# A change to a kernel

A Trainium2 kernel in raw Bass. Each change is traced through the code before it is run; then its result is given, and at the end why.

## The inputs

The reference program's inputs, by name, type and shape:

~~~text
x: float32 [1, 128, 256]
ctx_1024: float32 [1, 12544, 256]
mask_SxS2_ik0: int32 [128, 12544]
mask_BxSxS2_ff0: float32 [1, 128, 12544]
L0_xattn_W: float32 [256, 512]
L0_xattn_b: float32 [256]
L0_attn_ln_g: float32 [256]
L0_attn_ln_b: float32 [256]
L0_attn_W_qkv: float32 [256, 768]
L0_attn_b_qkv: float32 [768]
L0_attn_W_gate: float32 [256, 256]
L0_attn_b_gate: float32 [256]
L0_attn_W_proj: float32 [256, 256]
L0_attn_b_proj: float32 [256]
L0_ffn_Wg: float32 [8, 256]
L0_ffn_W1: float32 [8, 704, 256]
L0_ffn_W2: float32 [8, 704, 256]
L0_ffn_W3: float32 [8, 256, 704]
L1_xattn_w_sim: float32 [768]
L1_xattn_b_sim: float32 [1]
L1_xattn_W_qv: float32 [1024, 256]
L1_xattn_b_qv: float32 [256]
L1_attn_Wk: float32 [256, 256]
L1_attn_Wq: float32 [256, 256]
L1_attn_Wv: float32 [256, 256]
L1_attn_Wu: float32 [256, 256]
L1_attn_kln_w: float32 [16]
L1_attn_kln_b: float32 [16]
L1_attn_qln_w: float32 [16]
L1_attn_qln_b: float32 [16]
L1_ffn_ln_gamma: float32 [256]
L1_ffn_ln_beta: float32 [256]
L1_ffn_fc1_q: int32 [256, 1024]
L1_ffn_fc1_scales: float32 [2, 1024]
L1_ffn_fc1_bias: float32 [1024]
L1_ffn_fc2_q: int32 [1024, 256]
L1_ffn_fc2_scales: float32 [8, 256]
L1_ffn_fc2_bias: float32 [256]
L2_xattn_Wq: float32 [256, 256]
L2_xattn_bq: float32 [256]
L2_xattn_Wk: float32 [256, 256]
L2_xattn_bk: float32 [256]
L2_xattn_Wv: float32 [256, 256]
L2_xattn_bv: float32 [256]
L2_xattn_Wo: float32 [256, 256]
L2_xattn_bo: float32 [256]
L2_attn_Wq: float32 [256, 256]
L2_attn_Wk: float32 [256, 256]
L2_attn_Wv: float32 [256, 256]
L2_attn_Wo: float32 [256, 256]
L2_ffn_gate_w: float32 [8, 256]
L2_ffn_expert_bias: float32 [8]
L2_ffn_w_up: float32 [8, 1024, 256]
L2_ffn_w_down: float32 [8, 256, 1024]
L3_xattn_Wq: float32 [256, 256]
L3_xattn_Wk: float32 [256, 256]
L3_xattn_Wv: float32 [256, 256]
L3_xattn_Wo: float32 [256, 256]
L3_attn_q: float32 [256]
L3_attn_k: float32 [256]
L3_attn_log_decay: float32 [16]
L3_attn_norm_weight: float32 [256]
L3_attn_o_w: float32 [256, 256]
L3_ffn_gate_w: float32 [8, 256]
L3_ffn_wi_gate: float32 [8, 1024, 256]
L3_ffn_wi_up: float32 [8, 1024, 256]
L3_ffn_wo: float32 [8, 256, 1024]
~~~

## The kernel

This version passes the check below. Parts that the changes do not touch are left out, as marked.

~~~python
from contextlib import ExitStack
import numpy as np
import concourse.bass as bass
import concourse.mybir as mybir
F32 = mybir.dt.float32
F32R = mybir.dt.float32r
I32 = mybir.dt.int32
ALU = mybir.AluOpType
ACT = mybir.ActivationFunctionType
X = mybir.AxisListType.X
P = 128
D = 256
KD = D // P
# ... lines 14 to 17 left out
NK = 12544
TK = 112
HC = 896
CH = 2 * HC
NC = NK // CH
TC = CH // TK
TH = HC // TK
BANK = 512
# ... lines 26 to 29 left out
LAYERS = ["L0x", "L0a", "L0f", "L1x", "L1a", "L1f", "L2x", "L2a", "L2f", "L3x", "L3a", "L3f"]
FF = {"L0f": 704, "L2f": 1024, "L3f": 1024}
GATED = ("L0f", "L3f")
PACKS = {
    "L0x": dict(w1=512, w2=512, b=256),
    "L0a": dict(qkv=1536, gate=512, proj=512, ln_g=256, ln_b=256, b_qkv=768, b_gate=256, b_out=256),
    "L0f": dict(gate=16),
    "L1x": dict(w_qv=2048, w_sim=768, b_sim=1, b_out=256),
    "L1a": dict(qkv=1536, proj=512, ln_w=512, ln_b=512),
    "L1f": dict(ln_g=256, ln_b=256, b1=1024, b2=256),
    "L2x": dict(wq=512, wk=512, wv=512, proj=512, bq=256, bk=2, bv=256, b_out=256),
    "L2a": dict(qkv=1536, proj=512),
# ... lines 42 to 46 left out
CONSTS = dict(ident=128, causal=128, causal_bias=128, steps=128, head=8, part=2, before=64)
NORM = {"dve": ["var", "xn", "xT"], "pool": ["rstd"], "pe": ["xnT"], "act": []}
NORM2 = {"dve": ["var2", "x2", "x2T"], "pool": ["rstd2"], "pe": ["x2T_ps"], "act": []}
TAIL = {"dve": ["o", "oT"], "pool": [], "pe": ["oT_ps", "out"], "act": []}
def stage_lists(layers):
# ... lines 52 to 55 left out
    for layer in layers:
# ... lines 57 to 67 left out
        elif layer == "L1a":
# ... lines 69 to 81 left out
        elif layer in ("L2x", "L3x"):
# ... lines 83 to 90 left out
        add(layer, dve=["end"])
    return lists
TB = CH // P
PAIRS = NC * NP
# ... lines 95 to 102 left out
def projected(m, i):
    c, j = divmod(m, NP)
    if c + 1 >= NC or i >= len(PROJECTED[j]):
# ... lines 106 to 131 left out
def build(nc, a, layers=LAYERS):
    ctx = ExitStack()
    with ctx:
        def sb(name, shape, dt=F32):
            return ctx.enter_context(nc.sbuf_tensor(name, shape, dt))
        def sem(name):
            return ctx.enter_context(nc.semaphore(name))
        S4 = ctx.enter_context(nc.psum_tensor("S4", [P, 4, BANK], F32))
        T2 = ctx.enter_context(nc.psum_tensor("T2", [P, 2, BANK], F32))
        O2 = ctx.enter_context(nc.psum_tensor("O2", [P, 2, BANK], F32))
        S4f = S4[:, :, :].rearrange("p b n -> p (b n)")
# ... lines 143 to 145 left out
        xT = sb("xT", [P, KD, P])
        x2T = sb("x2T", [P, KD, P])
# ... lines 148 to 179 left out
        def ring(u):
            b = UNIT_AT[u] % RING
            return T2[:, b] if b < 2 else O2[:, 0]
# ... lines 183 to 195 left out
        C = {}
# ... lines 197 to 199 left out
        ident = C["ident"]
        def pk(layer, name, k=None):
# ... lines 202 to 223 left out
        parts4 = sb("parts", [P, NC, 2, KD])
# ... lines 225 to 228 left out
        STAGES = stage_lists(layers)
# ... lines 230 to 243 left out
        def packed(eng, layer):
            eng.wait_ge(pack_in[LAYERS.index(layer) % 2], 16 * (layers.index(layer) // 2 + 1))
        L = {}
        def sems(layer, *names):
            L[layer] = {n: sem(f"{layer}_{n}") for n in names}
        for layer in layers:
            if layer == "L0x":
                sems(layer, "ctx_in0", "ctx_in1", "ctx_in2", "summed")
# ... lines 252 to 265 left out
        def _(sp):
            def load_pack(layer):
                n = layers.index(layer)
                if n >= 2:
                    need(sp, "dve", f"{layers[n - 2]}.end")
# ... lines 271 to 275 left out
            for layer in layers[:2]:
# ... lines 277 to 280 left out
            def load_up(layer, e, b):
                m = KD * (2 if layer in GATED else 1) * FF[layer]
                sp.dma_start(fb[:, b, 0:m], a[f"up_{layer}"][bass.ds(e, 1)].rearrange(
                    "a p n -> p (a n)")).then_inc(L[layer][f"up_in{b}"], 16)
            def load_down(layer, e, b):
                F = FF[layer]
                m = KD * (2 if layer in GATED else 1) * F
                sp.dma_start(fb[0:F // E, b, m:m + E * D], a[f"down_{layer}"][bass.ds(e, 1)].rearrange(
                    "a p n -> p (a n)")).then_inc(L[layer][f"down_in{b}"], 16)
# ... lines 290 to 293 left out
            def load_quantised(layer):
                for b in range(2):
                    sp.dma_start(fb[:, b, 0:2048].bitcast(I32), a[f"fc{b + 1}_q"]).then_inc(L[layer]["q_in"], 16)
                    sp.dma_start(fb[:, b, 2048:4096], a[f"fc{b + 1}_scales"]).then_inc(L[layer]["q_in"], 16)
            for i, layer in enumerate(layers):
                prev = layers[i - 1] if i else None
                if layer == "L0x":
                    s = L[layer]
                    bufs = [ctx_in[:, :, :, :].rearrange("p h k n -> p (h k n)"),
                            sc[:, 0:2, :].rearrange("p a n -> p (a n)"), arena[:, 0:KD * CH]]
                    for c in range(NC):
                        if c >= 3:
                            sp.wait_ge(s["summed"], c - 2)
# ... lines 307 to 310 left out
                elif layer == "L1x":
                    s = L[layer]
# ... lines 313 to 322 left out
                    with sp.Fori(1, NC // 2) as n:
# ... lines 324 to 326 left out
                    for q in range(2):
                        sp.wait_ge(s["s_ready"], 2 * NC - 5 + q)
                        load_half(2 * NC - 2 + q, q)
# ... lines 330 to 334 left out
                    with sp.Fori(1, NC) as c:
# ... lines 336 to 338 left out
                elif layer in ("L2x", "L3x"):
                    s = L[layer]
                    def load_mask(c):
                        dst = mask_in.bitcast(I32) if layer == "L2x" else mask_in
                        sp.dma_start(dst, a[f"mask_{layer}"][c]).then_inc(s["mask_in"], 16)
                    for half in range(2):
                        load_ctx(s[f"ctx_in{half}"], half, half)
                    if prev:
                        need(sp, "dve", f"{prev}.end")
                    load_mask(0)
                    if i + 1 < len(layers):
                        load_pack(layers[i + 1])
                    def load_keys(c, hf):
                        sp.wait_ge(s["t_dve"], emptied(("K", c, hf, KEY_UNITS - 1)))
                        if c:
                            sp.wait_ge(s["s_ready"], 2 * (NP * (c - 1) + NP // 2 * (hf + 1)))
                        for r in range(KEY_COPIES):
                            sp.dma_start(keys4[r::KEY_COPIES, hf * HH // 2:(hf + 1) * HH // 2, :].bitcast(F32),
                                         keys_hl[:, r % 2, :].bitcast(F32)).then_inc(s[f"keys_in{hf}"], 16)
                    def load_next_ctx(c, half):
                        if c + 1 >= NC:
                            return
                        sp.wait_ge(s["t_ready"], UNIT_AT["K", c, 1, 2 * half + 1] + 1)
                        load_ctx(s[f"ctx_in{half}"], 2 * c + 2 + half, half)
                    for c in range(NC):
                        if c:
                            sp.wait_ge(s["mask_taken"], c)
                            load_mask(c)
                        load_keys(c, 0)
                        load_next_ctx(c, 0)
                        load_keys(c, 1)
                        load_next_ctx(c, 1)
                elif layer == "L1f" and i == 0:
                    load_quantised(layer)
                elif layer in FF:
                    s = L[layer]
                    per = 2 if layer in GATED else 1
                    if i == 0:
                        load_first(layer)
                    with sp.Fori(1, E // 2) as n:
                        for b in range(2):
                            sp.wait_ge(s["g_ready"], 2 * per * n + per * (b - 1))
                            load_up(layer, 2 * n + b, b)
                            sp.wait_ge(s["y_ready"], 2 * n + (b - 1))
                            load_down(layer, 2 * n + b, b)
                if i + 1 < len(layers) and (layers[i + 1] in FF or layers[i + 1] == "L1f"):
                    if prev:
                        need(sp, "dve", f"{prev}.end")
                    (load_first if layers[i + 1] in FF else load_quantised)(layers[i + 1])
                if i + 2 < len(layers) and layers[i + 1] not in ("L2x", "L3x"):
                    load_pack(layers[i + 2])
            need(sp, "dve", f"{layers[-1]}.end")
            sp.dma_start(a["out"], x[:, :]).then_inc(stored, 16)
            sp.wait_ge(stored, 16)
        @block.gpsimd
        def _(pool):
            def power(layer, stage, of, t, out):
                need(pool, "dve", f"{layer}.{of}")
                done("pool", nc.gpsimd.tensor_tensor(out, t, minus_half[:, 0:t.shape[1]], ALU.pow), f"{layer}.{stage}")
            nc.gpsimd.memset(minus_half[:, :], -0.5).then_inc(filled, 1)
            pool.wait_ge(filled, 1)
            for layer in layers:
                power(layer, "rstd", "var", mv[:, 1:2], rstd)
                if layer in ("L0a", "L1f"):
                    power(layer, "rstd2", "var2", mv[:, 1:2], rstd)
                elif layer == "L1a":
                    power(layer, "rstd2", "var2", head_a, head_b)
                elif layer == "L3a":
                    power(layer, "rstd2", "var2", mv[:, 1:2], rstd)
                elif layer == "L2f":
                    power(layer, "rstd3", "var3", mv[:, 1:2], rstd)
                elif layer == "L1x":
                    need(pool, "dve", f"{layer}.max")
                    done("pool", nc.gpsimd.partition_all_reduce(gmax, row_max, P, bass.bass_isa.ReduceOp.max),
                         f"{layer}.gmax")
        @block.tensor
        def _(pe):
            mm = nc.tensor.matmul
            def transposes(out, src, n, w=P):
                for t in range(n):
                    last = nc.tensor.transpose(out[0:w, t * P:(t + 1) * P], src[:, t * w:(t + 1) * w], ident)
                return last
            def product(out, lhsT, rhs, n=KD):
# ... lines 422 to 442 stand in the diff
                for b in range(4):
                    last = mm(S4[:, b], stat[:, b // 2, :], rhs[:, 4 * b:4 * b + 4, :], start=True, stop=True)
                return last
            def cross(layer):
                s = L[layer]
                wq, wk, wv = (pk(layer, n, KD) for n in ("wq", "wk", "wv"))
                def bank_free(u):
                    if UNIT_AT[u] >= RING:
                        v = UNITS[UNIT_AT[u] - RING]
                        pe.wait_ge(s[f"t_{emptied_by(v)}"], emptied(v))
                def key_unit(c, hf, nb):
                    u = ("K", c, hf, nb)
                    pe.wait_ge(s[f"ctx_in{nb // 2}"], 16 * (c + 1))
                    bank_free(u)
                    for k in range(KD):
                        last = mm(ring(u)[:, 0:HC // 2], wk[:, k, hf * P:(hf + 1) * P],
                                  ctx_in[:, nb // 2, k, (nb % 2) * (HC // 2):(nb % 2 + 1) * (HC // 2)],
                                  start=(k == 0), stop=(k == KD - 1))
                    last.then_inc(s["t_ready"], 1)
                def value_unit(c, b):
                    u = ("V", c, b)
                    pe.wait_ge(s[f"ctx_in{(2 * b + 1) // (TB // 2)}"], 16 * (c + 1))
                    bank_free(u)
                    for t in (2 * b, 2 * b + 1):
                        half, at = divmod(t, TB // 2)
                        for k in range(KD):
                            last = mm(ring(u)[:, (t % 2) * D:(t % 2 + 1) * D], ctx_in[:, half, k, at * P:(at + 1) * P],
                                      wv[:, k, :], start=(k == 0), stop=(k == KD - 1))
                    last.then_inc(s["t_ready"], 1)
                def scores(m, half):
                    c, j = divmod(m, NP)
                    if half == 0 and j % (NP // 2) == 0:
                        pe.wait_ge(s[f"keys_in{j // (NP // 2)}"], KEY_COPIES * 16 * (c + 1))
                    if m or half:
                        pe.wait_ge(s["s_taken"], 4 * m + 2 * half)
                    for n0, n1 in ((0, BANK), (BANK, HC)):
                        for i in range(2):
                            own = slice(HR * i, HR * (i + 1))
                            last = mm(S4f[:, i * 2 * BANK + n0:i * 2 * BANK + n1], q4[own, j, :],
                                      keys4[own, j, half * HC + n0:half * HC + n1], start=True, stop=True)
                    last.then_inc(s["s_ready"], 1)
                def turn(m, g):
                    u = ("T", m, g)
                    if g == 0:
                        pe.wait_ge(s["p_ready"], 2 * m + 1)
                    if 4 * g < TB <= 4 * g + 3:
                        pe.wait_ge(s["p_ready"], 2 * m + 2)
                    bank_free(u)
                    for t in range(4):
                        i, b = divmod(4 * g + t, TB)
                        last = nc.tensor.transpose(ring(u)[:, t * P:(t + 1) * P],
                                                   weights_of(2 * m + i)[:, b * P:(b + 1) * P], ident)
                    last.then_inc(s["t_ready"], 1)
                def multiply(m):
                    c, j = divmod(m, NP)
                    if j == 0:
                        pe.wait_ge(s["t_dve"], emptied(("V", c, VALUE_UNITS - 1)))
                    if m % 2 == 0 and m:
                        pe.wait_ge(s["o_taken"], m // 2)
                    pe.wait_ge(s["t_dve"], emptied(("T", m, TURNS - 1)))
                    pe.wait_ge(s["t_act"], emptied(("T", m, TURNS - 2)))
                    for t in range(2 * TB):
                        i, b = divmod(t, TB)
                        g = t % 4
                        at = (2 * (m % 2) + i) * P
                        last = mm(O2[32 * g:32 * g + 32, 1, at:at + P], vv[:, c % 2, b, j * 32:(j + 1) * 32],
                                  pT2[:, t * P:(t + 1) * P], start=(b < 4), stop=(b >= TB - 4))
                    last.then_inc(s["pv_done"], 1)
                def turn_quad(quad):
                    u = ("O", quad)
                    pe.wait_ge(s["o_taken"], quad + 1)
                    bank_free(u)
                    transposes(ring(u), o_sb, 4).then_inc(s["t_ready"], 1)
                need(pe, "dve", f"{layer}.xT")
                for nb in range(KEY_UNITS):
                    key_unit(0, 0, nb)
                done("pe", product(O2[:, 1, 0:D], xT, wq), f"{layer}.q_ps")
                need(pe, "dve", f"{layer}.q")
                for half in range(2):
                    last = transposes(S4[:, half], work[:, BANK * (half + 1):BANK * (half + 2)], 4)
                done("pe", last, f"{layer}.qT_ps")
                for b in range(VALUE_UNITS):
                    value_unit(0, b)
                need(pe, "dve", f"{layer}.q4")
                for half in range(2):
                    scores(0, half)
                    for nb in (2 * half, 2 * half + 1):
                        key_unit(0, 1, nb)
                def project(m, i):
                    u = projected(m, i)
                    if u:
                        (key_unit if u[0] == "K" else value_unit)(*u[1:])
                for m in range(PAIRS):
                    turn(m, 0)
                    turn(m, 1)
                    if m + 1 < PAIRS:
                        scores(m + 1, 0)
                    turn(m, 2)
                    turn(m, 3)
                    project(m, 0)
                    turn(m, 4)
                    if quad_turned(m) is not None:
                        turn_quad(quad_turned(m))
                    if m + 1 < PAIRS:
                        scores(m + 1, 1)
                    for g in range(5, TURNS):
                        turn(m, g)
# ... lines 550 to 556 stand in the diff
                m = KD * F
                per = 2 if layer in GATED else 1
                def down(e, b, n):
                    w = fb[0:F // E, b, per * m:][:, 0:E * D].rearrange("p (t n) -> p t n", t=E)
                    pe.wait_ge(s[f"down_in{b}"], 16 * n + 16)
                    pe.wait_ge(s["t_dve"], e + 1)
                    pe.wait_ge(s["t_act"], e + 1)
                    for t in range(E):
                        last = mm(O2[:, b, 0:D], hidT[0:F // E, t, :], w[:, t, :], start=(t == 0), stop=(t == E - 1))
                    last.then_inc(s["y_ready"], 1)
                def expert(e, b, n, first=False):
                    pe.wait_ge(s[f"up_in{b}"], 16 * n + 16)
                    for j in range(per):
                        w = fb[:, b, j * m:(j + 1) * m].rearrange("p (k n) -> p k n", k=KD)
                        for i in range(2):
                            last = product(S4[:, 2 * j + i, 0:F // 2], xT, w[:, :, i * F // 2:(i + 1) * F // 2])
                        last.then_inc(s["g_ready"], 1)
                    if not first:
                        down(e - 1, 1 - b, n - (1 - b))
                    pe.wait_ge(s["h_ready"], e + 1)
                    for j in range(2):
                        last = transposes(T2[:, j], hid[:, j * F // 2:(j + 1) * F // 2], 4, F // E)
                        last.then_inc(s["t_ready"], 1)
                expert(0, 0, 0, True)
                expert(1, 1, 0)
                with pe.Fori(1, E // 2) as n:
                    for b in range(2):
                        expert(2 * n + b, b, n)
                down(E - 1, 1, E // 2 - 1)
            pe.wait_ge(consts_in, 16)
            for layer in layers:
                norm(layer)
                packed(pe, layer)
                if layer == "L0x":
# ... lines 591 to 596 stand in the diff
                                  stop=(k == KD - 1))
                    done("pe", last, f"{layer}.out")
                elif layer == "L0a":
                    norm2(layer)
# ... lines 601 to 652 stand in the diff
                    cross(layer)
                elif layer in FF:
                    need(pe, "dve", f"{layer}.xT")
                    done("pe", product(O2[:, 0, 0:E], xT, pk(layer, "gate", KD)), f"{layer}.logit")
                    if layer == "L3f":
                        need(pe, "dve", f"{layer}.onehot")
                        mm(O2[:, 1, 0:E], C["causal"], one0, start=True, stop=True)
                        done("pe", mm(O2[:, 1, E:2 * E], C["causal"], one1, start=True, stop=True), f"{layer}.pos")
# ... lines 661 to 666 stand in the diff
                    def sim(n, q, first=False):
                        pe.wait_ge(s[f"ctx_in{q}"], 16 * n + 16)
                        if q >= 2 or not first:
                            pe.wait_ge(s["s_taken"], 4 * n + (q - 1))
                        for n0, n1 in ((0, BANK), (BANK, HC)):
                            for k in range(KD):
                                last = mm(S4f[:, q % 2 * 2 * BANK + n0:q % 2 * 2 * BANK + n1], x2T[:, k, :],
                                          half_in(q)[:, k, n0:n1], start=(k == 0), stop=(k == KD - 1))
                        last.then_inc(s["s_ready"], 1)
                    for q in range(4):
                        sim(0, q, True)
                    with pe.Fori(1, NC // 2) as n:
                        for q in range(4):
                            sim(n, q)
                    for q in range(2):
                        sim(NC // 2, q)
                    def turn(c, half, first=False):
                        pe.wait_ge(s["p_ready"], 2 * c + half + 1)
                        if half or not first:
                            pe.wait_ge(s["t_dve"], 2 * c + half)
                            pe.wait_ge(s["t_act"], 2 * c + half)
                        for g in range(2):
                            last = transposes(T2[:, g], sc[:, half, 4 * g * TK:(4 * g + 4) * TK], 4, TK)
                            last.then_inc(s["t_ready"], 1)
                    def multiply(c, half, first=False):
                        pe.wait_ge(s[f"nat_in{half}"], 16 * c + 16)
                        if not first:
                            pe.wait_ge(s["pv_taken"], 2 * c - 1 + half)
                        for g in range(2):
                            pe.wait_ge(s["t_act" if g else "t_dve"], 2 * c + half + 1)
                            for i in range(4):
                                t = 4 * g + i
                                last = mm(O2[:, half, 0:D], pT[0:TK, 2 * half + g, i * P:(i + 1) * P],
                                          fb[0:TK, half, t * D:(t + 1) * D], start=(t == 0), stop=(t == TH - 1))
                        last.then_inc(s["pv_ready"], 1)
                    turn(0, 0, True)
                    turn(0, 1)
                    multiply(0, 0, True)
                    turn(1, 0)
                    multiply(0, 1, True)
                    turn(1, 1)
                    multiply(1, 0)
                    with pe.Fori(2, NC) as c:
                        turn(c, 0)
                        multiply(c - 1, 1)
                        turn(c, 1)
                        multiply(c, 0)
                    multiply(NC - 1, 1)
# ... lines 715 to 723 stand in the diff
                    for k in range(8):
                        last = mm(O2[:, 1, 0:D], xT[:, k, :] if k < 2 else fT[:, k - 2, :], w[:, k, :],
                                  start=(k == 0), stop=(k == 7))
                    done("pe", last, f"{layer}.out")
        @block.scalar
        def _(act):
            def cross(layer):
                s = L[layer]
                bias = pk(layer, "bk") if layer == "L2x" else None
                def key_unit(c, hf, nb):
                    u = ("K", c, hf, nb)
                    act.wait_ge(s["t_ready"], UNIT_AT[u] + 1)
                    if nb == 0 and hf:
                        act.wait_ge(s["keys_in0"], KEY_COPIES * 16 * (c + 1))
                    elif nb == 0 and c:
                        act.wait_ge(s["keys_in1"], KEY_COPIES * 16 * c)
                    dst = keys_hl[:, 0, nb * (HC // 2):(nb + 1) * (HC // 2)]
                    src = ring(u)[:, 0:HC // 2]
                    if bias is None:
                        ins = nc.scalar.activation(dst, src, ACT.Copy)
                    else:
                        ins = nc.scalar.activation(dst, src, ACT.Identity, bias=bias[:, hf:hf + 1])
                    ins.then_inc(s["up_taken"], 1)
                def take_turned(m, g):
                    u = ("T", m, g)
                    act.wait_ge(s["t_ready"], UNIT_AT[u] + 1)
                    if m:
                        act.wait_ge(s["pv_done"], m)
                    nc.scalar.activation(pT2[:, g * BANK:(g + 1) * BANK], ring(u), ACT.Copy).then_inc(s["t_act"], 1)
                def take_quad(quad):
                    act.wait_ge(s["pv_done"], 2 * (quad + 1))
                    if quad:
                        act.wait_ge(s["t_ready"], UNIT_AT["O", quad - 1] + 1)
                    nc.scalar.activation(o_sb[:, :], O2[:, 1, :], ACT.Copy).then_inc(s["o_taken"], 1)
                def soften(n):
                    c, h = divmod(n, H)
                    act.wait_ge(s["s_taken"], 4 * (n // 2) + 3 + n % 2)
                    nc.scalar.activation(weights_of(n), weights_of(n), ACT.Exp, bias=n_best[c % 2][:, h:h + 1],
                                         scale=-1.0, accum_out=l_new[c % 2][:, h:h + 1]).then_inc(s["p_ready"], 1)
                if bias is not None:
                    packed(act, layer)
                for nb in range(KEY_UNITS):
                    key_unit(0, 0, nb)
                for n in range(2):
                    for nb in (2 * n, 2 * n + 1):
                        key_unit(0, 1, nb)
                    soften(n)
                def project(m, i):
                    u = projected(m, i)
                    if u and u[0] == "K":
                        key_unit(*u[1:])
                for m in range(PAIRS):
                    if quad_turned(m) is not None:
                        take_quad(quad_turned(m))
                    take_turned(m, 2)
                    take_turned(m, 3)
                    project(m, 0)
                    take_turned(m, 4)
                    take_turned(m, 5)
                    if m + 1 < PAIRS:
                        soften(2 * m + 2)
                    project(m, 1)
                    if m + 1 < PAIRS:
                        soften(2 * m + 3)
                    if m % NP == NP - 2:
                        act.wait_ge(s["delta"], m // NP + 1)
                        nc.scalar.activation(alpha, alpha, ACT.Exp).then_inc(s["alpha"], 1)
                take_quad(PAIRS // 2 - 1)
            def experts(layer):
                s = L[layer]
                F = FF[layer]
                per = 2 if layer in GATED else 1
                fn = ACT.Silu if layer in GATED else ACT.Gelu
                def expert(e):
                    act.wait_ge(s["g_ready"], per * e + 1)
                    nc.scalar.activation(gated[:, 0:F].rearrange("p (i n) -> p i n", i=2), S4[:, 0:2, 0:F // 2], fn) \
                        .then_inc(s["act_done"], 1)
                    act.wait_ge(s["t_ready"], 2 * e + 2)
                    nc.scalar.activation(hidT[0:F // E, 4:8, :].rearrange("p t n -> p (t n)"), T2[0:F // E, 1, :],
                                         ACT.Copy).then_inc(s["t_act"], 1)
# ... lines 804 to 806 left out
            for layer in layers:
# ... lines 808 to 813 left out
                elif layer == "L1a":
# ... lines 815 to 836 left out
                elif layer == "L1x":
                    s = L[layer]
                    need(act, "pool", f"{layer}.gmax")
                    need(act, "dve", f"{layer}.max")
                    def soften(c, first):
                        for half in range(2):
# ... lines 843 to 850 left out
                            nc.scalar.activation(pT[0:TK, 2 * half + 1, :], T2[0:TK, 1, :], ACT.Copy) \
                                .then_inc(s["t_act"], 1)
                    soften(0, True)
                    with act.Fori(1, NC) as c:
# ... lines 855 to 857 left out
        def _(dve):
# ... lines 859 to 868 left out
            def variance(src, layer, stage):
                link(V.bn_stats(stats, src))
                link(V.bn_aggr(mv, stats))
                done("dve", V.tensor_scalar(mv[:, 1:2], mv[:, 1:2], 1e-5, None, ALU.add), f"{layer}.{stage}")
            def scaled(out, src):
                return V.tensor_scalar(out, src, mv[:, 0:1], rstd, ALU.subtract, ALU.mult)
            def norm(layer):
# ... lines 876 to 879 left out
                done("dve", V.tensor_copy(xT[:, :, :].rearrange("p k n -> p (k n)"), T2[:, 0, 0:D]), f"{layer}.xT")
            def norm2(layer):
# ... lines 882 to 888 left out
                done("dve", V.tensor_copy(x2T[:, :, :].rearrange("p k n -> p (k n)"), T2[:, 1, 0:D]), f"{layer}.x2T")
            def tail(layer):
                need(dve, "pe", f"{layer}.oT_ps")
                done("dve", V.tensor_copy(oT.rearrange("p k n -> p (k n)"), T2[:, 1, 0:D]), f"{layer}.oT")
                need(dve, "pe", f"{layer}.out")
                residual(layer, O2[:, 0, 0:D])
# ... lines 895 to 905 left out
            def ranks(src):
                a3 = half.rearrange("p (e j) -> p e j", e=E)
                b3 = eye_a.rearrange("p (e j) -> p e j", e=E)
                link(V.tensor_tensor(b3, bcast(src, E, False), bcast(src, E), ALU.is_equal))
                link(V.tensor_tensor(eye_a, eye_a, C["before"], ALU.mult))
                link(V.tensor_tensor(a3, bcast(src, E, False), bcast(src, E), ALU.is_gt))
                link(V.tensor_tensor(half, half, eye_a, ALU.add))
                link(V.tensor_reduce(rank, a3, X, ALU.add))
            def softmax_gate(layer, bias):
                need(dve, "pe", f"{layer}.logit")
                if bias is None:
                    link(V.tensor_copy(prob, O2[:, 0, 0:E]))
                else:
                    link(V.tensor_tensor(prob, O2[:, 0, 0:E], bias, ALU.add))
# ... lines 920 to 924 left out
            def experts(layer):
                s = L[layer]
                F = FF[layer]
                per = 2 if layer in GATED else 1
                def add_up(e, b):
                    dve.wait_ge(s["y_ready"], e + 1)
                    V.tensor_tensor(yacc, O2[:, b, 0:D], yacc, ALU.add).then_inc(s["y_taken"], 1)
                    dve.wait_ge(s["y_taken"], e + 1)
                def expert(e, b, first=False):
# ... lines 934 to 936 left out
                    if layer in GATED:
                        dve.wait_ge(s["g_ready"], per * e + per)
                        V.scalar_tensor_tensor(
                            hid[:, 0:F].rearrange("p (i n) -> p i n", i=2), S4[:, 2:4, 0:F // 2], wcur[:, b:b + 1],
# ... lines 941 to 948 left out
                    V.tensor_copy(hidT[0:F // E, 0:4, :].rearrange("p t n -> p (t n)"), T2[0:F // E, 0, :]) \
# ... lines 950 to 956 left out
            def cross(layer):
                s = L[layer]
                packed(dve, layer)
                def key_unit(c, hf, nb):
# ... lines 961 to 963 left out
                    src = ring(u)[:, 0:HC // 2]
                    if layer == "L2x":
                        ins = V.scalar_tensor_tensor(low, src, pk(layer, "bk")[:, hf:hf + 1], up.bitcast(F32),
                                                     ALU.add, ALU.subtract)
                    else:
                        ins = V.tensor_tensor(low, src, up.bitcast(F32), ALU.subtract)
# ... lines 970 to 983 left out
                def take_quad(quad):
# ... lines 985 to 987 left out
                    src = ring(u).rearrange("p (a b g m d) -> p a b m d g", a=2, b=2, g=4, m=2)
                    dst = oc[:, h * 4 * DH:(h + 1) * 4 * DH].rearrange("p (a b d) -> p a b d", a=2, b=2)
                    for b in range(2):
                        last = V.tensor_reduce(dst[:, :, b], src[:, :, b, b], X, ALU.add)
# ... lines 992 to 1030 left out
                q_ps = O2[:, 1, 0:D]
# ... lines 1032 to 1058 left out
                for m in range(PAIRS):
# ... lines 1060 to 1074 left out
                    if j == NP - 2:
                        dve.wait_ge(s["s_taken"], 4 * (m + 2))
                        V.tensor_tensor(alpha, n_best[c % 2], n_best[1 - c % 2], ALU.subtract).then_inc(s["delta"], 1)
                        if c + 1 < NC:
# ... lines 1079 to 1083 left out
                sum_up(NC - 1)
                add_up(NC - 1)
# ... lines 1086 to 1092 left out
                tail(layer)
            dve.wait_ge(x_in, 16)
            dve.wait_ge(consts_in, 16)
            for layer in layers:
# ... lines 1097 to 1099 left out
                if layer == "L0x":
                    s = L[layer]
                    bufs = [ctx_in[:, :, :, :].rearrange("p h k n -> p (h k n)"),
                            sc[:, 0:2, :].rearrange("p a n -> p (a n)"), arena[:, 0:KD * CH]]
                    for c in range(NC):
                        dve.wait_ge(s[f"ctx_in{c % 3}"], 32 * (c // 3 + 1))
                        V.tensor_reduce(parts4[:, c], bufs[c % 3].rearrange("p (h k n) -> p h k n", h=2, k=KD),
                                        X, ALU.add).then_inc(s["summed"], 1)
                    dve.wait_ge(s["summed"], NC)
                    link(V.tensor_reduce(mean, parts4.rearrange("p c h k -> p k (c h)"), X, ALU.add))
                    link(V.tensor_scalar(mean, mean, 1.0 / NK, None, ALU.mult))
                    done("dve", V.tensor_copy(x2T[:, :, :], bcast(mean, P)), f"{layer}.mean")
                    need(dve, "pe", f"{layer}.out")
                    residual(layer, O2[:, 0, 0:D])
                elif layer == "L0a":
                    norm2(layer)
                    need(dve, "pe", f"{layer}.gate_ps")
                    done("dve", V.tensor_tensor(x2[:, :], O2[:, 0, 0:D], pk(layer, "b_gate"), ALU.add), f"{layer}.g")
                    need(dve, "pe", f"{layer}.qkv_ps")
                    qk = work[:, 0:2 * D]
                    link(V.tensor_tensor(qk, S4[:, 0], pk(layer, "b_qkv")[:, 0:2 * D], ALU.add))
                    link(V.memset(vaug, 1.0))
                    V.tensor_tensor(vaug[:, :, 0:DH], S4[:, 1, 0:D].rearrange("p (h d) -> p h d", h=H),
# ... lines 1123 to 1132 left out
                elif layer == "L2a":
                    need(dve, "pe", f"{layer}.qkv_ps")
                    qk = work[:, 0:2 * D]
                    done("dve", V.tensor_scalar(work[:, 512:1024], S4[:, 0], 0.0, None, ALU.min), f"{layer}.neg")
                    link(V.memset(vaug, 1.0))
                    V.tensor_copy(vaug[:, :, 0:DH], S4[:, 1, 0:D].rearrange("p (h d) -> p h d", h=H))
                    link(V.tensor_scalar(qk, S4[:, 0], 0.0, None, ALU.max))
                    need(dve, "act", f"{layer}.elu")
                    done("dve", V.tensor_tensor(qk, qk, work[:, 512:1024], ALU.add), f"{layer}.qk")
                if layer in ("L0a", "L2a"):
                    need(dve, "pe", f"{layer}.qkT_ps")
                    V.tensor_copy(halfT.rearrange("p k n -> p (k n)"), T2[:, 0, D:2 * D])
                    spread(T2[:, 0], f"{layer}.qblk")
# ... lines 1146 to 1149 left out
                    link(V.tensor_copy(num, O2[:, 1, 0:H * (DH + 1)].rearrange("p (h n) -> p h n", h=H)))
# ... lines 1151 to 1157 left out
                    tail(layer)
                elif layer == "L1a":
# ... lines 1160 to 1162 left out
                    V.tensor_copy(vaug[:, :, 0:DH], S4[:, 1, 0:D].rearrange("p (h d) -> p h d", h=H))
                    link(V.tensor_copy(qk, S4[:, 0]))
# ... lines 1165 to 1176 left out
                    V.tensor_copy(halfT.rearrange("p k n -> p (k n)"), T2[:, 0, 0:D])
                    spread(T2[:, 0, D:2 * D], f"{layer}.kblk")
# ... lines 1179 to 1189 left out
                    done("dve", V.tensor_tensor(x2h, O2[:, 1, 0:D].rearrange("p (h d) -> p h d", h=H),
                                                bcast(head_a[:, 0:H], DH), ALU.mult), f"{layer}.o")
                    tail(layer)
                elif layer == "L3a":
# ... lines 1194 to 1208 left out
                    link(V.tensor_copy(x2[:, :], O2[:, 1, 0:D]))
# ... lines 1210 to 1215 left out
                    tail(layer)
                elif layer == "L1f":
                    norm2(layer)
                    dve.wait_ge(L[layer]["q_in"], 64)
# ... lines 1220 to 1230 left out
                    link(V.tensor_tensor(x2[:, :], O2[:, 0, 0:D], pk(layer, "b2"), ALU.add))
# ... lines 1232 to 1236 left out
                elif layer in FF:
                    V.memset(yacc, 0.0)
                    if layer == "L0f":
                        need(dve, "pe", f"{layer}.logit")
                        link(V.tensor_copy(prob, O2[:, 0, 0:E]))
# ... lines 1242 to 1253 left out
                    else:
# ... lines 1255 to 1265 left out
                        link(V.tensor_scalar(half[:, 0:2 * E], O2[:, 1, 0:2 * E], float(CAPACITY), None, ALU.is_le))
# ... lines 1267 to 1278 left out
                elif layer == "L1x":
                    s = L[layer]
# ... lines 1281 to 1287 left out
                    done("dve", V.tensor_copy(x2T[:, :, :].rearrange("p k n -> p (k n)"), T2[:, 1, 0:D]), f"{layer}.AT")
                    with dve.Fori(0, NC) as c:
# ... lines 1290 to 1294 left out
                    dve.wait_ge(s["s_taken"], 2 * NC)
# ... lines 1296 to 1300 left out
                    def turned(c, i, first):
# ... lines 1302 to 1304 left out
                        V.tensor_copy(pT[0:TK, 2 * i, :], T2[0:TK, 0, :]).then_inc(s["t_dve"], 1)
                    def multiplied(c, i):
                        dve.wait_ge(s["pv_ready"], 2 * c + i + 1)
                        V.tensor_tensor(acc, O2[:, i, 0:D], acc, ALU.add).then_inc(s["pv_taken"], 1)
# ... lines 1309 to 1312 left out
                    with dve.Fori(1, NC) as c:
# ... lines 1314 to 1317 left out
                    multiplied(NC - 1, 1)
                    dve.wait_ge(s["p_ready"], 2 * NC)
# ... lines 1320 to 1329 left out
                    link(V.reciprocal(rec, O2[:, 0, D:D + 1]))
                    link(V.tensor_scalar(f[2], O2[:, 0, 0:D], rec, None, ALU.mult))
# ... lines 1332 to 1335 left out
                    residual(layer, O2[:, 1, 0:D])
# ... lines 1337 to 1351 left out
def layout(i):
# ... lines 1353 to 1355 left out
    out = {
        "x": i["x"][0],
        "consts": constants(),
        "ctx_cols": c.reshape(2 * NC, HC, KD, P).transpose(0, 3, 2, 1),
        "ctx_rows": c.reshape(2 * NC, TH, TK, D).transpose(0, 2, 1, 3).reshape(2 * NC, TK, TH * D),
        "mask_L2x": i["mask_SxS2_ik0"].reshape(P, NC, CH).transpose(1, 0, 2),
        "mask_L3x": i["mask_BxSxS2_ff0"][0].reshape(P, NC, CH).transpose(1, 0, 2),
# ... lines 1363 to 1381 left out
        "pack_L2a": pack(blocks(np.concatenate([i[f"L2_attn_W{n}"].T for n in "qkv"], axis=1)),
# ... lines 1383 to 1392 left out
    for layer, names in ups.items():
# ... lines 1394 to 1409 left out
~~~

## The check

Each version is built for the chip and then run in the instruction-level simulator with its race detector on. The run must end, and the outputs must be finite and agree with the reference within bounds. A version can fail by a data race, a semaphore race, a deadlock, NaN or inf, wrong values, a read of memory that it has not written, or a refusal by the build. The simulator fills memory that was never written with NaN and refuses most reads of bytes that still belong to an earlier tile.

## Change 1, to the kernel above

~~~diff
--- before.py
+++ after.py
@@ -422,21 +422,29 @@
                 for k in range(n):
                     last = mm(out, lhsT[:, k, :], rhs[:, k, :], start=(k == 0), stop=(k == n - 1))
                 return last
+            def warm(bank, n):
+                for _ in range(n):
+                    mm(bank[:, 0:P], ident, ident, start=True, stop=True)
             def norm(layer):
+                if layer != layers[0]:
+                    warm(T2[:, 0], 11)
                 need(pe, "dve", f"{layer}.xn")
                 done("pe", transposes(T2[:, 0], xn, KD), f"{layer}.xnT")
             def norm2(layer):
+                warm(T2[:, 1], 13)
                 need(pe, "dve", f"{layer}.x2")
                 done("pe", transposes(T2[:, 1], x2, KD), f"{layer}.x2T_ps")
-            def tail(layer):
+            def tail(layer, wait):
+                warm(S4[:, 0], wait)
                 need(pe, "dve", f"{layer}.o")
                 done("pe", transposes(T2[:, 1], x2, KD), f"{layer}.oT_ps")
                 need(pe, "dve", f"{layer}.oT")
                 done("pe", product(O2[:, 0, 0:D], oT, pk(layer, "proj", KD)), f"{layer}.out")
-            def qkv(layer, src):
+            def qkv(layer, src, wait):
                 w = pk(layer, "qkv", KD)
                 product(S4[:, 0], src, w[:, :, 0:2 * D])
                 done("pe", product(S4[:, 1, 0:D], src, w[:, :, 2 * D:3 * D]), f"{layer}.qkv_ps")
+                warm(O2[:, 1], wait)
                 need(pe, "dve", f"{layer}.qk")
                 done("pe", transposes(T2[:, 0], work, 2 * KD), f"{layer}.qkT_ps")
             def heads_products(stat, rhs):
@@ -550,7 +558,7 @@
                     project(m, 1)
                     multiply(m)
                 turn_quad(PAIRS // 2 - 1)
-                tail(layer)
+                tail(layer, 11)
             def experts(layer):
                 s = L[layer]
                 F = FF[layer]
@@ -591,6 +599,8 @@
                     need(pe, "dve", f"{layer}.xT")
                     for k in range(KD):
                         mm(O2[:, 0, 0:D], xT[:, k, :], pk(layer, "w1", KD)[:, k, :], start=(k == 0), stop=False)
+                    pe.wait_ge(L[layer]["summed"], NC - 1)
+                    warm(S4[:, 0], 13)
                     need(pe, "dve", f"{layer}.mean")
                     for k in range(KD):
                         last = mm(O2[:, 0, 0:D], x2T[:, k, :], pk(layer, "w2", KD)[:, k, :], start=False,
@@ -601,52 +611,61 @@
                     need(pe, "dve", f"{layer}.xT")
                     done("pe", product(O2[:, 0, 0:D], xT, pk(layer, "gate", KD)), f"{layer}.gate_ps")
                     need(pe, "dve", f"{layer}.x2T")
-                    qkv(layer, x2T)
+                    qkv(layer, x2T, 25)
                 elif layer in ("L1a", "L2a"):
                     need(pe, "dve", f"{layer}.xT")
-                    qkv(layer, xT)
+                    qkv(layer, xT, 55 if layer == "L1a" else 11)
                 if layer in ("L0a", "L2a"):
+                    warm(O2[:, 1], 11)
                     need(pe, "dve", f"{layer}.qblk")
                     done("pe", heads_products(halfT, blk), f"{layer}.A_ps")
+                    warm(O2[:, 1], 9)
                     need(pe, "dve", f"{layer}.AT")
                     for h in range(H):
                         last = mm(O2[:, 1, h * (DH + 1):(h + 1) * (DH + 1)], mats3[:, h, :], vaug[:, h, :],
                                   start=True, stop=True)
                     done("pe", last, f"{layer}.num_ps")
-                    tail(layer)
+                    tail(layer, 5)
                 elif layer == "L1a":
+                    warm(O2[:, 1], 11)
                     need(pe, "dve", f"{layer}.kblk")
                     done("pe", heads_products(halfT, blk), f"{layer}.S_ps")
+                    warm(O2[:, 1], 40)
                     need(pe, "act", f"{layer}.p")
                     for b in range(4):
                         last = transposes(S4[:, b], mats[:, b * BANK:(b + 1) * BANK], 4)
                     done("pe", last, f"{layer}.pT_ps")
+                    warm(O2[:, 1], 9)
                     need(pe, "dve", f"{layer}.pT")
                     for h in range(H):
                         last = mm(O2[:, 1, h * DH:(h + 1) * DH], matsT3[:, h, :], vaug[:, h, 0:DH],
                                   start=True, stop=True)
                     done("pe", last, f"{layer}.num_ps")
-                    tail(layer)
+                    tail(layer, 0)
                 elif layer == "L3a":
+                    warm(S4[:, 0], 48)
                     need(pe, "dve", f"{layer}.V")
                     for h in range(H):
                         last = mm(O2[:, 1, h * DH:(h + 1) * DH], mats3[:, h, :], vaug[:, h, 0:DH],
                                   start=True, stop=True)
                     done("pe", last, f"{layer}.num_ps")
-                    tail(layer)
+                    tail(layer, 13)
                 elif layer == "L1f":
                     norm2(layer)
                     need(pe, "dve", f"{layer}.x2T")
+                    warm(T2[:, 0], 34)
                     need(pe, "dve", f"{layer}.w")
                     w1 = fb[:, 0, 0:2048].rearrange("p (k n) -> p k n", k=KD)
                     w2 = fb[:, 1, 0:2048].rearrange("p (t n) -> p t n", t=8)
                     for i in range(2):
                         last = product(S4[:, i], x2T, w1[:, :, i * BANK:(i + 1) * BANK])
                     done("pe", last, f"{layer}.z_ps")
+                    warm(T2[:, 0], 9)
                     need(pe, "act", f"{layer}.y")
                     for i in range(2):
                         last = transposes(S4[:, 2 + i], hid[:, i * BANK:(i + 1) * BANK], 4)
                     done("pe", last, f"{layer}.yT_ps")
+                    warm(T2[:, 0], 3)
                     need(pe, "dve", f"{layer}.yT")
                     done("pe", product(O2[:, 0, 0:D], hidT, w2, 8), f"{layer}.out")
                 elif layer in ("L2x", "L3x"):
@@ -661,6 +680,7 @@
                     experts(layer)
                 elif layer == "L1x":
                     s = L[layer]
+                    warm(T2[:, 0], 9)
                     need(pe, "dve", f"{layer}.A")
                     done("pe", transposes(T2[:, 1], x2, KD), f"{layer}.AT_ps")
                     need(pe, "dve", f"{layer}.AT")
@@ -715,9 +735,11 @@
                     need(pe, "dve", f"{layer}.bat")
                     done("pe", mm(O2[:, 0, 0:D + 1], mats3[:, 0, :], work[:, 512:512 + D + 1], start=True, stop=True),
                          f"{layer}.hc_ps")
+                    warm(T2[:, 0], 6)
                     need(pe, "dve", f"{layer}.f")
                     transposes(S4[:, 0], arena[:, 0:512], 4)
                     done("pe", transposes(S4[:, 1], arena[:, 512:768], 2), f"{layer}.fT_ps")
+                    warm(T2[:, 0], 3)
                     need(pe, "dve", f"{layer}.fT")
                     w = pk(layer, "w_qv", 8)
                     fT = arena[:, 1024:1024 + 768].rearrange("p (k n) -> p k n", k=6)
~~~

### Trace

1. Hunks in order.
- Hunk 1a: new `warm(bank, n)`, which issues n matmuls of `ident` by `ident` into columns 0:128 of a PSUM bank with start=True.
- Hunk 1b: `norm` gains `warm(T2[:, 0], 11)` except for `layers[0]`; `norm2` gains `warm(T2[:, 1], 13)`; `tail` gains `warm(S4[:, 0], wait)`; `qkv` gains `warm(O2[:, 1], wait)` after `qkv_ps`.
- Hunk 2: the cross layers call `tail(layer, 11)`.
- Hunk 3: L0x gains `pe.wait_ge(summed, NC - 1)` and 13 matmuls into S4 bank 0.
- Hunk 4: L0a, L1a, L2a get warms on O2[:, 1]; L3a on S4[:, 0]; L1f on T2[:, 0].
- Hunk 5: L1x gets `warm(T2[:, 0], 9)` before `need A`.
- Hunk 6: L1x gets `warm(T2[:, 0], 6)` before `f` and 3 before `fT`.

2. Operand legality. `ident` has 128 columns in SBUF, loaded by the constants DMA; `pe.wait_ge(consts_in, 16)` stands before the layer loop. The output is [128, 128] float32 in one bank. The transposes already take it as an operand. Legal. `tail(layer, 0)` in L1a loops zero times. Every caller shown passes the new arguments.

3. Meaning of start=True. The Trainium skill on PSUM says that such a matmul clears the written-bits of the whole 2 KiB bank in the quadrants it touches. Does any warm fall in a bank with an open group? In L0x the group `start=(k == 0), stop=False` is open in O2[:, 0], but the warm goes to S4[:, 0], another bank. Elsewhere the group before each warm ends with stop=True, and the next real writer of the bank starts anew: `num_ps` on O2[:, 1] with start=True, transposes on T2. No sum is lost.

4. L0x wait. NC = 12544 / 1792 = 7, so PE waits for 6. DVE alone increments `summed`, once per `tensor_reduce`, to 7 in all. DVE's norm precedes this and PE has already waited for `xT`. The reductions depend on SP loads, which wait on `c - 2`, not on PE. No cycle, and one engine makes every increment.

5. `norm`'s warm on T2[:, 0]: who still reads that bank? After L0x and the attention layers, PE has waited for the DVE stage that read it: `xT`, `qblk` or `kblk`. After an expert layer, `down(E - 1, 1, E // 2 - 1)` waits for `t_dve` and `t_act` at E, so both halves of T2 were copied. After a cross layer, `multiply` waits for the turned units, and `tail` waits for `oT`, a DVE stage after the last `take_quad` reads. After L1x, `multiply(NC - 1, 1)` waits for `t_dve` 2*6 + 1 + 1 = 14, the last copy. Closed.

6. `norm2`'s warm on T2[:, 1]: L0a follows L0x, which shows no use of that bank. L1f follows L1a, whose tail waits for `oT`, the copy out of T2[:, 1]. Closed.

7. `tail`'s warm on S4[:, 0]. Cross layers: the last turn waits `p_ready` 2*m + 2; ACT's `soften(2m+1)` had waited `s_taken` 4*m + 4, so DVE is done with the last scores. L0a and L2a: PE waits `AT`, made after `A_ps`; the lines that copy S4 out are left out, but AT is the stage that feeds `mats3`. L3a: PE writes no product to S4 in that layer before its warm, so nothing there is awaited.

8. `qkv`'s warm on O2[:, 1]. L0a's gate product is in O2[:, 0], a different bank. L1a follows L1x, whose `residual(layer, O2[:, 1, 0:D])` precedes L1a's `xn` on DVE, and PE waits for `xn`. L2a follows L2x, where `take_quad` on ACT reads O2[:, 1] and `turn_quad` waits `o_taken`. The later O2[:, 1] warms in these layers come before `num_ps` refills it. Closed.

9. L1f's warm on T2[:, 0]: DVE's `norm` copies T2[:, 0] to `xT`. Before the warm stands `need(pe, "dve", f"{layer}.x2T")`, a later DVE stage than `xT` (the lists NORM and NORM2 give them in this order). So the copy has ended.

10. L1x's first warm, the same question. PE's sequence for L1x is `norm(layer)`, `packed(pe, layer)`, then the branch:
`s = L[layer]`
`warm(T2[:, 0], 9)`
`need(pe, "dve", f"{layer}.A")`.
`norm` ends with `done("pe", transposes(T2[:, 0], xn, KD), f"{layer}.xnT")`. The reader is DVE's `norm`, whose printed last line is `V.tensor_copy(xT[:, :, :]..., T2[:, 0, 0:D])`, stage `xT`. Unlike L0a, L1a or the expert layers, no `need(pe, "dve", f"{layer}.xT")` stands between. Does `packed` order it? It waits for `pack_in`, a DMA semaphore, which says nothing of DVE's copy. Does `need A` order it? It comes after the warm.

11. Following it: PE finishes the two transposes, signals `xnT`, and at once starts nine matmuls into columns 0:128 of T2 bank 0, all 128 partitions. DVE is released by that same signal and reads columns 0:256 of the bank. Neither waits for the other. The Trainium skill on PSUM says that a TensorE write and a VectorE read of one bank and quadrant at once are a collision that the hardware does not arbitrate, and engines are ordered only by semaphores. Besides, the warm can replace the first 128 columns of xnT with the identity, and L1x uses `xT[:, k, :] if k < 2` in its last product. Lines 876 to 879 of DVE's norm are left out, but the copy that needs `xnT` is printed, and L1x consumes its result.

12. Hunk 6. By the `f` warm, `multiply(NC - 1, 1)` had waited for the last T2 copies, and `bat` is later on DVE. T2[:, 0] has no reader left among the printed lines. S4 transposes are in other banks. Closed.

13. Weighing. The L1x warm on T2[:, 0] is unordered against DVE's copy to `xT` on every schedule, so the race detector should meet it as a PSUM conflict before any value is compared. Wrong values would follow behind it. Semaphores, operands and the other warms appear sound. The forecast is a data race in L1x.

Verdict before the run: it fails with a data race (chance of passing: 4 in 100).

### Result

The version failed with a data race.

~~~text
PsumBankConflict: PSUM bank conflict (core 0): DVE READ(T2) and the earlier PE WRITE(T2) both use PSUM bank 4, partitions 0-31, and nothing orders them: the earlier instruction is PE instruction #360 and engine DVE is only synchronized with PE instructions through #351.
Prior Instruction I-925 :  PE Matmult out=[dt.float32@T2_set:[[1024, 128], [1, 128]]] in=[dt.float32@consts_set:[[586, 128], [1, 128]], dt.float32@consts_set:[[586, 128], [1, 128]]] start_tensor_calc=True stop_tensor_calc=True tile_size=(128, 128) tile_position=(0, 0) 
Current Instruction I-14784 : DVE TensorCopy wait:S[pe_stages]>=14 out=[dt.float32@xT_set:[[256, 128], [1, 256]]] in=[dt.float32@T2_set:[[1024, 128], [1, 256]]]  update:S[dve_stages]++1
~~~

## Trying a fix

Steps 10 and 11 found it. DVE's TensorCopy into xT waits for `pe_stages` 14, L1x's `xnT` (2 + 9 + 2 earlier stages, then one). That orders PE only through #351; the nine matmuls of `warm(T2[:, 0], 9)` are #352 to #360. PE must await `xT` first.

~~~diff
--- before.py
+++ after.py
@@ -681,4 +681,5 @@
                 elif layer == "L1x":
                     s = L[layer]
+                    need(pe, "dve", f"{layer}.xT")
                     warm(T2[:, 0], 9)
                     need(pe, "dve", f"{layer}.A")
~~~

DVE signals `xT` only when its copy out of T2 bank 0 has ended, so the nine matmuls then follow the read. That copy waits for `xnT`, which PE signals before the new wait, so no cycle arises and no semaphore count changes. The other warms appear ordered after their banks' last readers. The main risk is a later warm whose reader stands in left-out lines, since the run stopped at this first conflict. Chance of passing: 90 in 100.

The patched version passed the check.

The pass confirms that the new wait orders the nine matmuls after DVE's read, and that no later conflict was hidden behind the first; it does not test a chip, as the patched version was not run on one. The patch cures the fault and keeps every added matmul. It gives up the overlap of L1x's first nine with DVE's copy into `xT`. No other printed place needs mending.

## Why change 1 failed

The rule that decides the case is the one that the message and the Trainium skill's page on PSUM both bear out: two engines that use one bank and quadrant need something that orders them, here a semaphore wait. Before the change PE issued no write to that bank at this point, and it reached its later ones past `need A`. A chip could fail too: the page gives `PSUM_COLLISION` and wrong read data, and the identity can overwrite xnT. That was not run on hardware.

The trace in hindsight. Step 10 decided it: it set L1x apart from layers where PE waits for `xT` after `norm`, and showed that `packed` and `need A` give no order. Step 11 followed it to the PSUM conflict. Step 7 puts the wait for `p_ready` 2*m + 2 in the last turn, but with TB = 1792 / 128 = 14 it stands in `turn(m, 3)`, which PE issues before the later turns and `tail`, so that step's conclusion stands. Step 5 is wrong in a detail: it has PE wait for `xT`, `qblk` or `kblk` in every attention layer, but in L3a PE waits for `V` and then, in `tail`, for `o` and `oT`. DVE reaches `oT` after its norm, so the `xT` copy has ended before L3f's warm. The step also leaves out L1f, where PE's wait for `x2T` covers the `xT` copy before L2x's warm.

Step 7 leaned on left-out lines for `AT`, and step 12 for where `bat` stands on DVE. The failing run had passed L0a by then; it stopped at the L1x conflict and did not test L2a or the place of `bat`. The patched version leaves all the other warms as they were and passed the check, which settles them for the checker, not for a chip.

To carry over. When dummy matmuls are added to keep TensorE busy, check for each group that every earlier read or write by another engine in the target PSUM bank and quadrants is ordered before them. A wait placed after them does not order it, and a wait on a DMA orders it only if that DMA was itself issued after the access had ended.
